# A change to a kernel

A Trainium2 kernel in Tile for eight cores. Each change is traced through the code before it is run; then its result is given, and at the end why.

## The inputs

From the reference program:

~~~python
kernel_name = 'mk_adj_resnorm_d4_adj_r2_29c656'
~~~

The reference program's inputs, by name, type and shape, before any split over the cores:

~~~text
x: bfloat16 [16, 512, 128]
adj: bfloat16 [512, 512]
L0_gnn_w3_w: bfloat16 [128, 256]
L0_gnn_w3_b: bfloat16 [128]
L0_gnn_u3_w: bfloat16 [128, 128]
L0_gnn_u3_b: bfloat16 [128]
L0_gnn_w4_w: bfloat16 [128, 256]
L0_gnn_w4_b: bfloat16 [128]
L0_gnn_w5_w: bfloat16 [128, 256]
L0_gnn_w5_b: bfloat16 [128]
L0_gnn_u5_w: bfloat16 [128, 128]
L0_gnn_u5_b: bfloat16 [128]
L1_gnn_Theta1: bfloat16 [640, 128]
L1_gnn_bias: bfloat16 [128]
L2_gnn_q: bfloat16 [128, 128]
L2_gnn_k: bfloat16 [128, 128]
L2_gnn_v: bfloat16 [128, 128]
L3_gnn_Ws: bfloat16 [3, 128, 128]
L3_gnn_bias: bfloat16 [128]
~~~

## The kernel

This version passes the check below.

~~~python
from concourse import mybir
from concourse.libnrt import PhysicalAddress, get_dma_mask_from_physical, logical_to_physical_core_id
from concourse.masks import make_identity
F32 = mybir.dt.float32
F16 = mybir.dt.float16
BF16 = mybir.dt.bfloat16
ACT = mybir.ActivationFunctionType
ALU = mybir.AluOpType
ENG = mybir.EngineType
P = 128
J = 4
N = 512
H = 256
NB = 2
STEPS = 5
EPS = 1e-5
CORES = 8
ARMS = 256
ORDER = ()
def input_shard_spec():
    return {"x": (("core_a", "core_b", "hbm"), None, None)}
class Plan:
    LAT = {"PE": 200.0, "ACT": 150.0, "DVE": 130.0, "POOL": 120.0}
    def __init__(self):
        self.ops = []
    def add(self, eng, dur, reads, writes, fn, bias=0.0):
        self.ops.append(([(eng, dur, fn)], list(reads), list(writes), bias))
    def either(self, variants, reads, writes, bias=0.0):
        self.ops.append((list(variants), list(reads), list(writes), bias))
    def graph(self):
        last_w, readers = {}, {}
        preds = [dict() for _ in self.ops]
        for i, (_, rd, wr, _) in enumerate(self.ops):
            def dep(k, kind):
                if k != i:
                    preds[i][k] = min(preds[i].get(k, 9), kind)
            for key in rd:
                if key in last_w:
                    dep(last_w[key], 0)
                readers.setdefault(key, []).append(i)
            for key in wr:
                if key in last_w:
                    dep(last_w[key], 1)
                for k in readers.get(key, ()):
                    dep(k, 2)
            for key in wr:
                last_w[key] = i
                readers[key] = []
        return preds
    def order(self):
        from heapq import heappush, heappop
        preds = self.graph()
        n = len(self.ops)
        succs = [[] for _ in range(n)]
        for i in range(n):
            for k, kind in preds[i].items():
                succs[k].append((i, kind))
        prio = [0.0] * n
        for i in range(n - 1, -1, -1):
            e, d, _ = self.ops[i][0][0]
            prio[i] = d + max((prio[k] + (self.LAT[e] if kind < 2 else 60.0) for k, kind in succs[i]), default=0.0)
        left = [len(p) for p in preds]
        free, end, eng = {}, [0.0] * n, [None] * n
        avail = [i for i in range(n) if not left[i]]
        out = []
        def ready(i, e):
            t = free.get(e, 0.0)
            for k, kind in preds[i].items():
                if eng[k] == e:
                    l = 0.0 if kind or e == "PE" else self.LAT[e]
                else:
                    l = 60.0 if kind == 2 else self.LAT[eng[k]]
                t = max(t, end[k] + l)
            return t
        while avail:
            c = [(ready(i, e), e, i, v) for i in avail for v, (e, _, _) in enumerate(self.ops[i][0])]
            t0 = min(x[0] for x in c)
            t, e, i, v = max((x for x in c if x[0] <= t0 + 1e-6), key=lambda x: (prio[x[2]] + self.ops[x[2]][3], -x[2]))
            avail.remove(i)
            eng[i] = e
            end[i] = free[e] = t + self.ops[i][0][v][1]
            out.append((i, v))
            for k, _ in succs[i]:
                left[k] -= 1
                if not left[k]:
                    avail.append(k)
        return out
def pe_t(n):
    return max(25.0, n / 1.95 + 2.5)
def act_t(n, aps=0, sb=False):
    return (93.0 if sb else 51.0) + 93.0 * aps + n / 1.2
def dve_t(n, acc=1, aps=0):
    return (65.0 + 57.0 * aps + n / acc) / 0.96
def kernel(tc, ins, outs):
    nc = tc.nc
    out = outs[0]
    v, s, g, pe = nc.vector, nc.scalar, nc.gpsimd, nc.tensor
    plan = Plan()
    add = plan.add
    with (
        tc.sbuf_pool(name="const", bufs=1) as cp,
        tc.sbuf_pool(name="work", bufs=2) as wp,
        tc.psum_pool(name="psum", bufs=1) as pp,
    ):
        tiles = {}
        def sb(name, shape, dt, tag=None):
            def get():
                if name not in tiles:
                    pool = wp if tag else cp
                    tiles[name] = pool.tile(shape, dt, tag=tag, name=name) if tag else pool.tile(shape, dt, name=name)
                return tiles[name]
            return get
        def ps(name, bank, dt=F32):
            def get():
                if name not in tiles:
                    tiles[name] = pp.tile([P, N], dt, tag="bank%d" % bank, name=name)
                return tiles[name]
            return get
        x_sb = cp.tile([P, NB, J, P], BF16, name="x_sb")
        a_nat = cp.tile([P, J, N], BF16, name="a_nat")
        w0 = cp.tile([P, 3, 256], BF16, name="w0")
        u0 = cp.tile([P, 2, P], BF16, name="u0")
        rows = cp.tile([1, 7, P], BF16, name="rows")
        th = cp.tile([P, 5, P], BF16, name="th")
        qkv = cp.tile([P, 3, P], BF16, name="qkv")
        ws = cp.tile([P, 3, P], BF16, name="ws")
        idb = cp.tile([P, P], BF16, name="idb")
        nidb = cp.tile([P, P], BF16, name="nidb")
        idh = cp.tile([P, P], F16, name="idh")
        noti = cp.tile([P, P], BF16, name="noti")
        cen = cp.tile([P, 3, P], BF16, name="cen")
        ones = cp.tile([P, N], BF16, name="ones")
        mhalf = cp.tile([P, J], F32, name="mhalf")
        scr = cp.tile([P, 2], F32, name="scr")
        mine = cp.tile([P, NB, J * P], BF16, name="mine")
        pieces = ((0, 0, N), (1, 0, H), (1, H, N))
        every = [cp.tile([P, CORES, hi - lo], BF16, name="every%d" % q) for q, (b, lo, hi) in enumerate(pieces)]
        adj_v = ins["adj"][:, :].rearrange("(p j) m -> p j m", j=J)
        x_v = ins["x"][:, :, :].rearrange("b (p j) f -> p b j f", j=J)
        for i in range(2):
            nc.sync.dma_start(out=a_nat[:, 2 * i:2 * i + 2, :], in_=adj_v[:, 2 * i:2 * i + 2, :])
        nc.scalar.dma_start(out=x_sb[:], in_=x_v)
        nc.scalar.dma_start(out=u0[:, 0, :], in_=ins["L0_gnn_u3_w"][:, :])
        for i, n in ((1, "L0_gnn_w4_w"), (0, "L0_gnn_w3_w"), (2, "L0_gnn_w5_w")):
            nc.sync.dma_start(out=w0[:, i, :], in_=ins[n][:, :])
        nc.scalar.dma_start(out=u0[:, 1, :], in_=ins["L0_gnn_u5_w"][:, :])
        v.memset(ones[:], 1.0)
        v.memset(mhalf[:], -0.5)
        make_identity(nc, idb[:])
        for i, n in enumerate(("L0_gnn_w3_b", "L0_gnn_u3_b", "L0_gnn_w4_b", "L0_gnn_w5_b", "L0_gnn_u5_b",
                               "L1_gnn_bias", "L3_gnn_bias")):
            g.dma_start(out=rows[:, i, :], in_=ins[n][:].rearrange("(o f) -> o f", o=1))
        nc.sync.dma_start(out=th[:], in_=ins["L1_gnn_Theta1"][:, :].rearrange("(k f) o -> f k o", f=P))
        for i, n in enumerate(("L2_gnn_q", "L2_gnn_k", "L2_gnn_v")):
            nc.sync.dma_start(out=qkv[:, i, :], in_=ins[n][:, :])
        nc.sync.dma_start(out=ws[:], in_=ins["L3_gnn_Ws"][:, :, :].rearrange("k f o -> f k o"))
        v.tensor_copy(idh[:], idb[:])
        v.tensor_scalar(nidb[:], idb[:], -1.0, None, ALU.mult)
        v.tensor_scalar(noti[:], idb[:], -1.0, 1.0, ALU.mult, ALU.add)
        for i, c in enumerate((1.0, 2.0, -1.0)):
            v.tensor_scalar(cen[:, i, :], idb[:], c, -c / P, ALU.mult, ALU.add)
        s.activation(scr[:, 0:1], mhalf[:, 0:1], ACT.Sigmoid)
        for e in every:
            g.memset(e[:], 0.0)
        warm = ps("warm", 7)
        for i in range(10):
            pe.matmul(warm()[:], ones[:, 0:P], ones[:], start=True, stop=True)
        AT = cp.tile([P, J, N], BF16, name="AT")
        a_v = a_nat[:].rearrange("p j (p2 j2) -> p j j2 p2", j2=J)
        def bk(i):
            return ("bank", i)
        def ev(n, o, i, rd, wr, acc=1, scale=None):
            aps = 0 if scale is None else 1
            plan.either([
                ("ACT", act_t(n, aps), (lambda: s.copy(o(), i())) if scale is None else
                 (lambda: s.activation(o(), i(), ACT.Copy, scale=scale()))),
                ("DVE", dve_t(n, acc, aps), (lambda: v.tensor_copy(o(), i())) if scale is None else
                 (lambda: v.tensor_scalar(o(), i(), scale(), None, ALU.mult)))], rd, wr)
        for j2 in range(J):
            t = ps("at%d" % j2, (0, 4, 1, 5)[j2], BF16)
            for j in range(J):
                add("PE", pe_t(P), [], [bk((0, 4, 1, 5)[j2])], lambda t=t, j=j, j2=j2: pe.transpose(
                    t()[:, j * P:(j + 1) * P], a_v[:, j, j2, :], idb[:]))
            ev(N, lambda j2=j2: AT[:, j2, :], lambda t=t: t()[:], [bk((0, 4, 1, 5)[j2])], [("AT", j2)], acc=2)
        W = cp.tile([P, 5, P], F16, name="W")
        wps = ps("wps", 2)
        def mm(o, l, r, start, stop, **kw):
            return lambda: pe.matmul(o(), l(), r(), start=start, stop=stop, **kw)
        def reg(t, a, b):
            return lambda: t()[:, a:b]
        def c_(ap):
            return lambda: ap
        for i in range(3):
            terms = [(w0[:, i, c * P:(c + 1) * P], idb) for c in range(2)]
            if i == 0:
                terms += [(w0[:, 1, c * P:(c + 1) * P], nidb) for c in range(2)]
            for k, (l, r) in enumerate(terms):
                add("PE", pe_t(P), [], [bk(2)], mm(reg(wps, i * P, (i + 1) * P), c_(l), c_(r[:]), k == 0, k == len(terms) - 1))
        add("PE", pe_t(P), [], [bk(2)], mm(reg(wps, 3 * P, 4 * P), c_(u0[:, 0, :]), c_(idb[:]), True, True))
        ev(N, c_(W[:, 0:4, :]), reg(wps, 0, N), [bk(2)], ["W"])
        wps2 = ps("wps2", 6)
        add("PE", pe_t(P), [], [bk(6)], mm(reg(wps2, 0, P), c_(u0[:, 1, :]), c_(idb[:]), True, True))
        b0 = cp.tile([P, 3], F32, name="b0")
        for c, rr in enumerate(((0, 1), (1, 2), (3, 4))):
            for k, r in enumerate(rr):
                add("PE", 25, [], [bk(6)], mm(reg(wps2, P + c, P + c + 1), c_(rows[:, r, :]), c_(ones[0:1, 0:1]), k == 0, k == 1))
        ev(P, c_(W[:, 4, :]), reg(wps2, 0, P), [bk(6)], ["W5"])
        add("ACT", act_t(3), [bk(6)], ["b0"], lambda: s.copy(b0[:], wps2()[:, P:P + 3]))
        xT0 = []
        for b in range(NB):
            bb = 4 * b + 3
            t = ps("xt0_%d" % b, bb, BF16)
            for j in range(J):
                add("PE", pe_t(P), [], [bk(bb)], lambda t=t, b=b, j=j: pe.transpose(
                    t()[:, j * P:(j + 1) * P], x_sb[:, b, j, :], idb[:]))
            d = cp.tile([P, N], F16, name="xT0_%d" % b)
            xT0.append(d)
            ev(N, lambda d=d: d[:], lambda t=t: t()[:], [bk(bb)], [("hT", b, 0), ("hT", b, 1)], acc=2)
        hT = [c_(xT0[b]) for b in range(NB)]
        htok = [c_(x_sb[:, b]) for b in range(NB)]
        HS = (slice(0, H), slice(H, N))
        yT, ytok = [None] * NB, [None] * NB
        def l0_step(b, t):
            last = t == STEPS - 1
            B = [4 * b + i for i in range(4)]
            id_ = "_%d_%d" % (b, t)
            h, hk = hT[b], htok[b]
            def w(nm, dt=F16, shape=(P, N)):
                return sb(nm + id_, list(shape), dt, tag="%s%d" % (nm, b))
            m = (ps("mA" + id_, B[0]), ps("mB" + id_, B[3]))
            pr = ps("pr" + id_, B[1])
            ph = (ps("phA" + id_, B[2]), ps("phB" + id_, B[3]))
            mT, r, rh, hv, z, hz, zv, hn = (w(n) for n in ("mT", "r", "rh", "hv", "z", "hz", "zv", "hn"))
            for j in range(J):
                for i, q in enumerate(HS):
                    add("PE", pe_t(H), [("htok", b, j // 2), ("AT", j)], [bk((B[0], B[3])[i])], lambda i=i, j=j, q=q: pe.matmul(
                        m[i]()[:, 0:H], hk()[:, j, :], AT[:, j, q], start=(j == 0), stop=(j == J - 1)))
            add("PE", pe_t(N), [("hT", b, 0), ("hT", b, 1), "W"], [bk(B[1])], lambda: pe.matmul(
                pr()[:], W[:, 3, :], h()[:], start=True, stop=True))
            for i, q in enumerate(HS):
                ev(H, lambda q=q: mT()[:, q], lambda i=i: m[i]()[:, 0:H], [bk((B[0], B[3])[i])], [("mT", b, i)])
            for i, q in enumerate(HS):
                add("PE", pe_t(H), [("mT", b, i)], [bk(B[1])], lambda i=i, q=q: pe.matmul(
                    pr()[:, q], W[:, 1, :], mT()[:, q], start=False, stop=True, skip_group_check=True))
            for i, q in enumerate(HS):
                add("PE", pe_t(H), [("mT", b, i)], [bk(B[2 + i])], lambda i=i, q=q: pe.matmul(
                    ph[i]()[:, 0:H], W[:, 2, :], mT()[:, q], start=True, stop=False))
            for i, q in enumerate(HS):
                add("ACT", act_t(H, 1), [bk(B[1]), "b0"], [("r", b, i)], lambda q=q: s.activation(
                    r()[:, q], pr()[:, q], ACT.Sigmoid, bias=b0[:, 1:2]))
                add("DVE", dve_t(H, 2), [("r", b, i), ("hT", b, i)], [("rh", b, i)], lambda q=q: v.tensor_mul(
                    rh()[:, q], r()[:, q], h()[:, q]))
                add("PE", pe_t(H), [("rh", b, i), "W5"], [bk(B[2 + i])], lambda i=i, q=q: pe.matmul(
                    ph[i]()[:, 0:H], W[:, 4, :], rh()[:, q], start=False, stop=True))
            add("PE", pe_t(N), [("mT", b, 0), ("mT", b, 1)], [bk(B[1])], lambda: pe.matmul(
                pr()[:], W[:, 0, :], mT()[:], start=False, stop=True, skip_group_check=True))
            add("ACT", act_t(N, 1), [bk(B[1]), "b0"], [("z", b), "sig"], lambda: s.activation(
                z()[:], pr()[:], ACT.Sigmoid, bias=b0[:, 0:1]))
            add("DVE", dve_t(N), [("z", b), ("hT", b, 0), ("hT", b, 1)], [("hz", b)], lambda: v.scalar_tensor_tensor(
                hz()[:], z()[:], 1.0, h()[:], ALU.subtract, ALU.mult))
            if last:
                yT[b] = sb("yT%d" % b, [P, N], F16)
            else:
                pt = (ps("ptA" + id_, B[1], F16), ps("ptB" + id_, B[2], F16))
                ht = w("htok", shape=(P, J, P))
            for i, q in enumerate(HS):
                add("ACT", act_t(H, 1), [bk(B[2 + i]), "b0"], [("hv", b, i)], lambda i=i, q=q: s.activation(
                    hv()[:, q], ph[i]()[:, 0:H], ACT.Tanh, bias=b0[:, 2:3]))
                add("DVE", dve_t(H, 2), [("z", b), ("hv", b, i)], [("zv", b, i)], lambda q=q: v.tensor_mul(
                    zv()[:, q], z()[:, q], hv()[:, q]))
                add("DVE", dve_t(H, 2), [("zv", b, i), ("hz", b)], [("hT", b, i)], lambda q=q: v.tensor_sub(
                    hn()[:, q], zv()[:, q], hz()[:, q]))
                if not last:
                    for j in range(2):
                        c = 2 * i + j
                        add("PE", pe_t(P), [("hT", b, i)], [bk(B[1 + i])], lambda i=i, j=j, c=c: pe.transpose(
                            pt[i]()[:, j * P:(j + 1) * P], hn()[:, c * P:(c + 1) * P], idh[:]))
                    ev(H, lambda i=i: ht()[:, 2 * i:2 * i + 2, :], lambda i=i: pt[i]()[:, 0:H], [bk(B[1 + i])], [("htok", b, i)], acc=2)
                else:
                    add("DVE", dve_t(H, 2), [("hT", b, i)], [("yT", b, i)], lambda q=q: v.tensor_add(
                        yT[b]()[:, q], hn()[:, q], xT0[b][:, q]))
            hT[b] = hn
            if not last:
                htok[b] = ht
        def rstd(b, nm, mv, keys):
            ve = sb("ve%s_%d" % (nm, b), [P, J], F32)
            rs = sb("rs%s_%d" % (nm, b), [P, J], F32)
            add("DVE", 71, keys, [("ve", b)], lambda: v.tensor_scalar(ve()[:], mv()[:, :, 1], EPS, None, ALU.add))
            add("POOL", 983, [("ve", b)], [("rs", b)],
                lambda: g.tensor_tensor(rs()[:], ve()[:], mhalf[:], ALU.pow), bias=1e6)
            return rs
        def moments(nm, j, b, src, keys, centred):
            mv = sb("mv%s_%d" % (nm, b), [P, J, 2], F32)
            st = sb("st%s_%d" % (nm, b), [P, J, 6], F32)
            jk = sb("jk%s_%d" % (nm, b), [P, J, P], F16)
            def dve():
                v.bn_stats(st()[:, j, :], src())
                v.bn_aggr(mv()[:, j, :], st()[:, j, :])
            var = [("DVE", dve_t(P) + 75, dve)]
            if centred:
                var.insert(0, ("ACT", 251, lambda: s.activation(jk()[:, j, :], src(), ACT.Square, scale=P ** -0.5, accum_out=mv()[:, j, 1:2])))
            plan.either(var, keys, [("mv", b, j)])
            return mv
        def horner(b, nm, yTt, ykeys, Wt, wkey, M, mkey, brow, banks, keep):
            cols = N if keep else 3 * P
            Ps = sb("P%s_%d" % (nm, b), [P, J, cols], F16)
            vv = sb("vv%s_%d" % (nm, b), [P, J, P], F16)
            pj = [ps("pp%s_%d_%d" % (nm, b, j), banks[j]) for j in range(J)]
            for j in range(J):
                add("PE", pe_t(N), [ykeys[j // 2], wkey], [bk(banks[j])], lambda j=j: pe.matmul(
                    pj[j]()[:], yTt()[:, j * P:(j + 1) * P], Wt[:].rearrange("p k o -> p (k o)"), start=True, stop=True))
                mv = moments(nm, j, b, lambda j=j: pj[j]()[:, 3 * P:N], [bk(banks[j])], True)
            rs = rstd(b, nm, mv, [("mv", b, j) for j in range(J)])
            for j in range(J):
                ev(cols, lambda j=j: Ps()[:, j, :], lambda j=j: pj[j]()[:, 0:cols], [bk(banks[j]), ("rs", b)], [("P", b, j)],
                   scale=lambda j=j: rs()[:, j:j + 1])
            vb, ob = (banks[0], banks[1]), (banks[2], banks[3])
            pv = [ps("pv%s_%d_%d" % (nm, b, i), vb[i]) for i in range(2)]
            po = [ps("po%s_%d_%d" % (nm, b, i), ob[i]) for i in range(2)]
            for i in range(2):
                add("PE", pe_t(H), ["brow"], [bk(ob[i])], lambda i=i: pe.matmul(
                    po[i]()[:, 0:H], ones[0:1, 0:P], brow, start=True, stop=False))
                add("PE", pe_t(H), [("P", b, 2 * i), ("P", b, 2 * i + 1)], [bk(ob[i])], lambda i=i: pe.matmul(
                    po[i]()[:, 0:H], idh[:], Ps()[:, 2 * i:2 * i + 2, 2 * P:3 * P], start=False, stop=False))
            for i in range(2):
                for j in range(J):
                    for jj in range(2):
                        j2 = 2 * i + jj
                        add("PE", pe_t(P), [("P", b, j), mkey], [bk(vb[i])], lambda i=i, j=j, jj=jj, j2=j2: pe.matmul(
                            pv[i]()[:, jj * P:(jj + 1) * P], M(j, j2), Ps()[:, j, 0:P],
                            start=(j == 0 and jj == 0), stop=(j == J - 1 and jj == 1), skip_group_check=True))
                add("DVE", dve_t(H), [bk(vb[i])] + [("P", b, j) for j in (2 * i, 2 * i + 1)], [("vv", b, i)], lambda i=i: v.tensor_add(
                    vv()[:, 2 * i:2 * i + 2, :], pv[i]()[:, 0:H].rearrange("p (j f) -> p j f", j=2), Ps()[:, 2 * i:2 * i + 2, P:2 * P]))
            for js in ((0, 1), (2, 3)):
                for i in range(2):
                    for j in js:
                        for jj in range(2):
                            j2 = 2 * i + jj
                            add("PE", pe_t(P), [("vv", b, j // 2), mkey], [bk(ob[i])], lambda i=i, j=j, jj=jj, j2=j2: pe.matmul(
                                po[i]()[:, jj * P:(jj + 1) * P], M(j, j2), vv()[:, j, :],
                                start=False, stop=(j == J - 1 and jj == 1)))
            return po, ob, Ps
        Tc = cp.tile([P, 4, P], F16, name="Tc")
        Sc = cp.tile([P, 4, P], F16, name="Sc")
        St = cp.tile([P, 3, P], F16, name="St")
        G = cp.tile([P, P], F16, name="G")
        qkT = cp.tile([P, 2, P], BF16, name="qkT")
        brow = cp.tile([1, 2, 2, P], F16, name="brow")
        bsum = cp.tile([1, 2], F32, name="bsum")
        a0d = cp.tile([P, J, P], BF16, name="a0d")
        at0d = cp.tile([P, J, P], BF16, name="at0d")
        dm = cp.tile([P, 4, J], F32, name="dm")
        ddg = cp.tile([P, J, P], F16, name="ddg")
        LT = cp.tile([P, J, N], F16, name="LT")
        def prep_weights(bank, nm, dst, key, groups):
            t = ps(nm, bank)
            add("POOL", 230, [], [key], lambda: g.tensor_copy(dst[:, 3, :], cen[:, 0, :]))
            for k, terms in enumerate(groups):
                for i, (c, r) in enumerate(terms):
                    add("PE", pe_t(P), [], [bk(bank)], mm(reg(t, k * P, (k + 1) * P), c_(cen[:, c, :]), c_(r), i == 0, i == len(terms) - 1))
            ev(384, c_(dst[:, 0:3, :]), reg(t, 0, 384), [bk(bank)], [key])
        def prep_weights2(bank, nm, dst, key, groups):
            t, t2 = ps(nm, bank), ps(nm + "2", bank)
            add("POOL", 230, [], [key], lambda: g.tensor_copy(dst[:, 3, :], cen[:, 0, :]))
            for k, terms in enumerate(groups):
                for i, (c, r) in enumerate(terms):
                    add("PE", pe_t(P), [], [bk(bank)], mm(reg(t, k * P, (k + 1) * P), c_(r), c_(cen[:, c, :]), i == 0, i == len(terms) - 1))
            ev(384, c_(St[:]), reg(t, 0, 384), [bk(bank)], [nm])
            for k in range(3):
                add("PE", pe_t(P), [nm], [bk(bank)], mm(reg(t2, k * P, (k + 1) * P), c_(St[:, k, :]), c_(cen[:, 0, :]), True, True))
            ev(384, c_(dst[:, 0:3, :]), reg(t2, 0, 384), [bk(bank)], [key])
        def prep_qk(bank):
            t, t2 = ps("qkt", bank, BF16), ps("gps", bank)
            for i in range(2):
                add("PE", pe_t(P), [], [bk(bank)], lambda i=i: pe.transpose(t()[:, i * P:(i + 1) * P], qkv[:, i, :], idb[:]))
            ev(H, c_(qkT[:]), reg(t, 0, H), [bk(bank)], ["qkT"])
            add("PE", pe_t(P), ["qkT"], [bk(bank)], mm(reg(t2, 0, P), c_(qkT[:, 0, :]), c_(qkT[:, 1, :]), True, True))
            ev(P, c_(G[:]), reg(t2, 0, P), [bk(bank)], ["G"])
        def prep_small():
            add("DVE", 200, [], ["bsum"], lambda: v.tensor_reduce(bsum[:, 0:1], rows[:, 6, :], mybir.AxisListType.X, ALU.add))
            add("DVE", 70, ["bsum"], ["bmean"], lambda: v.tensor_scalar(bsum[:, 1:2], bsum[:, 0:1], 1.0 / P, None, ALU.mult))
            for j in range(2):
                add("POOL", 230, [], ["brow"], lambda j=j: g.tensor_copy(brow[:, 0, j, :], rows[:, 5, :]))
                add("DVE", 160, ["bmean"], ["brow"], lambda j=j: v.tensor_scalar(brow[:, 1, j, :], rows[:, 6, :], bsum[:, 1:2], None, ALU.subtract))
            for j in range(J):
                add("POOL", 383, [], [("a0d", j)], lambda j=j: g.tensor_mul(a0d[:, j, :], a_v[:, j, j, :], noti[:]))
                add("POOL", 383, [("AT", j)], ["at0d"], lambda j=j: g.tensor_mul(at0d[:, j, :], AT[:, j, j * P:(j + 1) * P], noti[:]))
        def prep_deg(bank):
            t = ps("deg", bank)
            for j in range(J):
                for j2 in range(J):
                    l = at0d[:, j, :] if j == j2 else AT[:, j2, j * P:(j + 1) * P]
                    add("PE", 27, ["at0d", ("AT", j2)], [bk(bank)], mm(reg(t, j, j + 1), c_(l), c_(ones[:, 0:1]), j2 == 0, j2 == J - 1))
            add("DVE", 70, [bk(bank)], ["dmask"], lambda: v.tensor_scalar(dm[:, 0, :], t()[:, 0:J], 0.0, None, ALU.is_gt))
            add("DVE", 70, [bk(bank)], ["dsafe"], lambda: v.tensor_scalar(dm[:, 1, :], t()[:, 0:J], 1e-30, None, ALU.max))
            add("POOL", 983, ["dsafe"], ["dpow"], lambda: g.tensor_tensor(dm[:, 1, :], dm[:, 1, :], mhalf[:], ALU.pow))
            add("POOL", 150, ["dmask", "dpow"], ["dinv"], lambda: g.tensor_mul(dm[:, 2, :], dm[:, 1, :], dm[:, 0, :]))
            add("POOL", 150, ["dinv"], ["dneg"], lambda: g.tensor_scalar(dm[:, 3, :], dm[:, 2, :], -1.0, None, ALU.mult))
            for j in range(J):
                add("POOL", 492, ["dinv"], [("ddg", j)], lambda j=j: g.tensor_scalar(ddg[:, j, :], idh[:], dm[:, 2, j:j + 1], None, ALU.mult))
        def prep_lt(bank, j2):
            t = ps("lt%d" % j2, bank)
            for j in range(J):
                l = a0d[:, j, :] if j == j2 else a_v[:, j, j2, :]
                add("PE", pe_t(P), [("ddg", j), ("a0d", j)], [bk(bank)], mm(reg(t, j * P, (j + 1) * P), c_(l), c_(ddg[:, j, :]), True, True))
            add("ACT", act_t(N, 1), [bk(bank), "dneg"], ["LT"], lambda: s.activation(LT[:, j2, :], t()[:], ACT.Copy, scale=dm[:, 3, j2:j2 + 1]))
        prep_small()
        for t in range(STEPS):
            for b in range(NB):
                l0_step(b, t)
                k = NB * t + b
                if k == 0:
                    prep_weights(4 * b, "tps", Tc, "Tc", [[(1, th[:, 2, :]), (1, th[:, 4, :])], [(0, th[:, 1, :]), (0, th[:, 3, :])],
                                                          [(0, th[:, 0, :]), (2, th[:, 2, :]), (2, th[:, 4, :])]])
                elif k == 1:
                    prep_weights2(4 * b, "sps", Sc, "Sc", [[(1, ws[:, 2, :])], [(0, ws[:, 1, :])],
                                                          [(0, ws[:, 0, :]), (2, ws[:, 2, :]), (0, idb[:])]])
                elif k == 2:
                    prep_qk(4 * b)
                elif k == 3:
                    prep_deg(4 * b)
                elif 4 <= k < 8:
                    prep_lt(4 * b, k - 4)
        add("ACT", 1400, ["sig", ("hv", 0, 0), ("hv", 0, 1), ("hv", 1, 0), ("hv", 1, 1)], ["expset"], lambda: s.activation(scr[:, 1:2], mhalf[:, 0:1], ACT.Exp))
        x2, y2 = [None] * NB, [None] * NB
        for b in range(NB):
            B = [4 * b + i for i in range(4)]
            po, ob, Ps = horner(b, "1", yT[b], [("yT", b, 0), ("yT", b, 1)], Tc, "Tc", lambda j, j2: a_v[:, j, j2, :], "a",
                                brow[:, 0].rearrange("o j f -> o (j f)"), [B[0], B[3], B[1], B[2]], True)
            y = sb("y2_%d" % b, [P, J, P], F16)
            y2[b] = y
            for i in range(2):
                add("DVE", dve_t(H), [bk(ob[i]), ("P", b, 2 * i), ("P", b, 2 * i + 1)], [("y2", b, i)], lambda i=i, y=y, po=po, Ps=Ps: v.scalar_tensor_tensor(
                    y()[:, 2 * i:2 * i + 2, :], po[i]()[:, 0:H].rearrange("p (j f) -> p j f", j=2), 0.0,
                    Ps()[:, 2 * i:2 * i + 2, 3 * P:N], ALU.max, ALU.add))
                for j in (2 * i, 2 * i + 1):
                    mv = moments("2", j, b, lambda j=j, y=y: y()[:, j, :], [("y2", b, i)], False)
            rs = rstd(b, "2", mv, [("mv", b, j) for j in range(J)])
            x2[b] = sb("x2_%d" % b, [P, J, P], F16)
            for j in range(J):
                add("DVE", dve_t(P, 4, 2), [("y2", b, j // 2), ("mv", b, j), ("rs", b)], [("x2", b, j)], lambda b=b, j=j, y=y, mv=mv, rs=rs: v.tensor_scalar(
                    x2[b]()[:, j, :], y()[:, j, :], mv()[:, j, 0:1], rs()[:, j:j + 1], ALU.subtract, ALU.mult))
            pt = ps("pt2_%d" % b, B[0], F16)
            xT = sb("x2T_%d" % b, [P, N], F16)
            for j in range(J):
                add("PE", pe_t(P), [("x2", b, j)], [bk(B[0])], lambda j=j, b=b, pt=pt: pe.transpose(
                    pt()[:, j * P:(j + 1) * P], x2[b]()[:, j, :], idh[:]))
            ev(N, lambda xT=xT: xT()[:], lambda pt=pt: pt()[:], [bk(B[0])], [("x2T", b)], acc=2)
            py, px = ps("py_%d" % b, B[3]), ps("px_%d" % b, B[1])
            y2T = sb("y2T_%d" % b, [P, N], F16)
            xv = sb("xv_%d" % b, [P, J, P + 1], F16)
            add("PE", pe_t(N), [("x2T", b), "G"], [bk(B[3])], lambda py=py, xT=xT: pe.matmul(py()[:], G[:], xT()[:], start=True, stop=True))
            ev(N, lambda y2T=y2T: y2T()[:], lambda py=py: py()[:], [bk(B[3])], [("y2T", b)])
            add("POOL", 60, [], [("xv1", b)], lambda xv=xv: g.memset(xv()[:, :, P:P + 1], 1.0))
            for j in range(J):
                add("PE", pe_t(P), [("x2T", b)], [bk(B[1])], lambda j=j, px=px, xT=xT: pe.matmul(
                    px()[:, j * P:(j + 1) * P], xT()[:, j * P:(j + 1) * P], qkv[:, 2, :], start=True, stop=True))
            ev(N, lambda xv=xv: xv()[:, :, 0:P], lambda px=px: px()[:].rearrange("p (j f) -> p j f", j=J), [bk(B[1]), ("xv1", b)], [("xv", b)])
            E = sb("E_%d" % b, [P, J, N], F16)
            po = [ps("av_%d_%d" % (b, i), B[2 - i]) for i in range(2)]
            for j in range(J):
                sbk = B[0] if j % 2 == 0 else B[3]
                pS = ps("S_%d_%d" % (b, j), sbk)
                e = sb("e_%d_%d" % (b, j), [P, N], F16, tag="e%d" % b)
                add("PE", pe_t(N), [("x2T", b), ("y2T", b)], [bk(sbk)], lambda j=j, pS=pS, xT=xT, y2T=y2T: pe.matmul(
                    pS()[:], xT()[:, j * P:(j + 1) * P], y2T()[:], start=True, stop=True))
                add("ACT", act_t(N), [bk(sbk), "expset"], [bk(sbk)], lambda pS=pS: s.activation(
                    pS()[:], pS()[:], ACT.Tanh, scale=1.0 / (8.0 * 128.0 ** 0.5)))
                add("ACT", act_t(N), [bk(sbk), "expset"], [("e", b, j % 2)], lambda pS=pS, e=e: s.activation(e()[:], pS()[:], ACT.Exp, scale=8.0))
                add("DVE", dve_t(N, 2), [("e", b, j % 2)], [("E", b, j)], lambda j=j, E=E, e=e: v.tensor_mul(E()[:, j, :], e()[:], AT[:, j, :]))
                for i in range(2):
                    for nn in range(2):
                        n = 2 * i + nn
                        add("PE", pe_t(129), [("E", b, j), ("xv", b)], [bk(B[2 - i])], lambda i=i, j=j, nn=nn, n=n, po=po, E=E, xv=xv: pe.matmul(
                            po[i]()[:, nn * 129:(nn + 1) * 129], E()[:, j, n * P:(n + 1) * P], xv()[:, j, :],
                            start=(j == 0 and nn == 0), stop=(j == J - 1 and nn == 1), skip_group_check=True))
            y3 = sb("y3_%d" % b, [P, J, P], F16)
            rd = sb("rd_%d" % b, [P, J], F32)
            for i in range(2):
                add("DVE", 70, [bk(B[2 - i])], [("rd", b, i)], lambda i=i, rd=rd, po=po: v.reciprocal(
                    rd()[:, 2 * i:2 * i + 2], po[i]()[:, 0:258].rearrange("p (n c) -> p n c", n=2)[:, :, P]))
                for nn in range(2):
                    n = 2 * i + nn
                    add("DVE", dve_t(P, 1, 1), [bk(B[2 - i]), ("rd", b, i), ("x2", b, n)], [("y3", b, i)], lambda i=i, nn=nn, n=n, y3=y3, po=po, rd=rd, b=b: v.scalar_tensor_tensor(
                        y3()[:, n, :], po[i]()[:, nn * 129:nn * 129 + P], rd()[:, n:n + 1], x2[b]()[:, n, :], ALU.mult, ALU.add))
            pt = ps("pt3_%d" % b, B[0], F16)
            y3T = sb("y3T_%d" % b, [P, N], F16)
            for j in range(J):
                add("PE", pe_t(P), [("y3", b, j // 2)], [bk(B[0])], lambda j=j, y3=y3, pt=pt: pe.transpose(
                    pt()[:, j * P:(j + 1) * P], y3()[:, j, :], idh[:]))
            ev(N, lambda y3T=y3T: y3T()[:], lambda pt=pt: pt()[:], [bk(B[0])], [("y3T", b)], acc=2)
            po, ob, _ = horner(b, "3", y3T, [("y3T", b), ("y3T", b)], Sc, "Sc", lambda j, j2: LT[:, j, j2 * P:(j2 + 1) * P], "LT",
                               brow[:, 1].rearrange("o j f -> o (j f)"), [B[3], B[2], B[1], B[0]], False)
            def row(j, po=po):
                return lambda: po[j // 2]()[:, (j % 2) * P:(j % 2 + 1) * P]
            for j in range(J):
                mv = moments("4", j, b, row(j), [bk(ob[j // 2])], True)
            rs = rstd(b, "4", mv, [("mv", b, j) for j in range(J)])
            for j in range(J):
                ev(P, c_(mine[:, b, j * P:(j + 1) * P]), row(j), [bk(ob[j // 2]), ("rs", b)], [("out", b, j // 2)],
                   scale=lambda j=j, rs=rs: rs()[:, j:j + 1])
        def send(sems, key, sem, dst, src):
            for arm in tc.SwitchCoreId([ENG.Pool], n=ARMS):
                rank = arm.logical % CORES
                me = arm.pa.phys
                root = logical_to_physical_core_id(arm.logical - rank, arm.node_id_4)
                if rank:
                    pa = PhysicalAddress.from_phys(root, node_id=arm.node_id_4)
                    sems[0].remote_dma(dst(rank), src, remote_sem=sems[0].sems[sem], pid=pa.pnc, routing_id=pa.rid,
                                       dma_engine_mask=get_dma_mask_from_physical(me, root))
                else:
                    sems[0].wait_entry_barrier(synchronizes=[every[sem][:]])
                    total = sum(bin(get_dma_mask_from_physical(logical_to_physical_core_id(arm.logical + r, arm.node_id_4), root)).count("1")
                                for r in range(1, CORES))
                    sems[0].wait_inc(sems[0].sems[sem], total, acquire=[every[sem][:]])
        cc = []
        for q, (b, lo, hi) in enumerate(pieces):
            add("POOL", 1000, [("out", b, i) for i in range(2) if lo <= i * H < hi], [("sent", q)],
                lambda q=q, b=b, lo=lo, hi=hi: send(cc, ("sent", q), q, lambda r: every[q][:, r, :], mine[:, b, lo:hi]))
        order = ORDER or plan.order()
        with tc.collective(replica_groups=[list(range(CORES))], shared_outs=[e[:] for e in every], sems=3) as c:
            cc.append(c)
            with tc.manual_schedule(engines={ENG.PE, ENG.DVE, ENG.Activation, ENG.Pool}):
                for i, k in order:
                    plan.ops[i][0][k][2]()
        ov = out[:, :, :].rearrange("(r b) (p j) f -> p b r (j f)", b=NB, j=J)
        for q, (b, lo, hi) in enumerate(pieces):
            nc.scalar.dma_start(out=ov[:, b, 0, lo:hi], in_=mine[:, b, lo:hi])
            nc.sync.dma_start(out=ov[:, b, 1:CORES, lo:hi], in_=every[q][:, 1:CORES, :])
~~~

## The check

Each version is built for the chip and then run in the instruction-level simulator with its race detector on. The run must end, and the outputs must be finite and agree with the reference within bounds. A version can fail by a data race, a semaphore race, a deadlock, NaN or inf, wrong values, a read of memory that it has not written, or a refusal by the build. The simulator fills memory that was never written with NaN and refuses most reads of bytes that still belong to an earlier tile. Tile gives a tile its slot at its first write; tiles of one tag take their slots in the order in which the code first writes them, while other ready work may be reordered; a deadlock over slots is found when the kernel is built.

## Change 1, to the kernel above

~~~diff
--- before.py
+++ after.py
@@ -16,7 +16,38 @@
 EPS = 1e-5
 CORES = 8
 ARMS = 256
-ORDER = ()
+ORDER = [(int(w[:-1]), "ab".index(w[-1])) for w in (
+    "5a 6a 10a 11a 15a 16a 0a 1a 39a 40a 41a 42a 44a 45a 46a 43b 47a 48a 7a 17a 18a 2a 3a 8a 12a 19a 13a 557a 4b 61a 144a 30a 9a 64a 63a 55a 20a "
+    "21a 22a 14a 23a 739a 108a 57a 66a 65a 24a 99a 25a 26a 27a 59a 28a 68a 70a 29b 67a 56a 69a 109a 111a 58a 72a 73b 31a 32a 33a 34a 35a 36a 71a "
+    "51a 49a 37a 74a 60a 38a 75a 50a 113a 115a 52a 81a 62a 76a 77a 118b 100a 78a 53a 110a 112a 82a 114a 54a 84a 79a 122a 117b 83a 85a 80a 116a "
+    "121a 93a 145a 146a 86a 119a 120a 87a 147a 148a 149a 101a 102a 126a 94a 103a 104a 105a 88a 106a 123a 95a 89a 107a 96a 97a 127a 129a 124a 150a "
+    "90a 91a 98b 128a 125a 130a 92b 151a 152a 153a 163a 132a 156a 131a 158a 160a 138a 162a 155a 154a 157a 133a 159a 165b 161a 134a 164a 169a 139a "
+    "135a 136a 168a 140a 166a 137b 167a 141a 142a 204a 173a 143b 197a 199a 170a 201a 174a 203a 196a 171a 198a 206a 200a 176a 172a 202a 177a 210a "
+    "175a 205b 191a 192a 179a 232a 233a 234a 178a 209a 207a 193a 208a 235a 236a 185a 237a 238a 239a 240a 241a 180a 242a 243a 244a 245a 246a 247a "
+    "194a 211a 181a 249a 214a 248a 182a 186a 183a 250a 212a 195a 217a 187a 184a 213a 215a 188a 218a 189a 257a 259a 190b 265a 251a 220a 261a 255a "
+    "219a 263a 258a 260a 266a 252a 262a 264a 254a 221a 216a 268a 267b 270a 226a 253a 222a 269a 271a 227a 256a 223a 275a 224a 293a 294a 228a 295a "
+    "225a 296a 276a 229a 230a 272a 306a 231b 299a 297a 301a 273a 303a 278a 274a 305a 279a 298a 300a 308b 302a 304a 281a 277a 280a 312a 307a 287a "
+    "334a 335a 282a 309a 310a 283a 311a 336a 288a 316a 337a 284a 285a 289a 313a 286b 290a 338a 291a 317a 319a 314a 339a 292b 318a 320a 315a 341a "
+    "343a 345a 328a 347a 321a 340a 322a 342a 344a 346a 348a 329a 323a 349a 375a 376a 330a 377a 352a 324a 350a 351a 378a 325a 353a 354a 331a 332a "
+    "326a 357a 333b 355a 327a 360a 358a 379a 388a 380a 359a 361a 382a 384a 386a 356a 381a 369a 389b 383a 385a 363a 362a 387a 416a 417a 418a 390a "
+    "419a 391a 393a 370a 420a 394a 364a 392a 371a 365a 395a 372a 373a 366a 398a 367a 396a 368a 401a 399a 374a 397a 429a 402a 400a 421a 423a 404a "
+    "422a 403a 425a 424a 410a 426a 428a 427a 405a 431a 411a 406a 430a 435a 412a 407a 408a 434a 413a 409b 414a 432a 433a 415b 453a 455a 436a 457a "
+    "459a 454a 439a 456a 437a 458a 462b 460a 442a 440a 438a 463b 466a 443a 441a 461a 464a 449a 465a 444a 467a 445a 471a 450a 446a 468a 451a 447a "
+    "474a 452a 472a 492a 475a 469a 490a 448a 470a 493a 488a 476a 477a 486a 473a 489a 487b 491a 478a 481a 494a 479a 495a 485a 482a 480a 483a 670a "
+    "484a 668a 499b 672a 674a 498a 496b 502a 497a 500a 503a 673b 504a 505a 675a 669b 513a 514a 506a 507a 671b 508a 509a 510a 511a 501a 676a 515a "
+    "512a 516a 517a 677a 518a 519a 520a 522a 526a 521a 523a 524a 525a 527a 528a 529a 534a 535a 536a 678a 537a 530a 531a 532a 541a 533a 680a 538a "
+    "686a 687a 542a 679a 682a 539a 540a 681a 695a 543a 696a 697a 698a 699a 700a 688a 544a 689a 690a 691a 545a 692a 693a 701a 702a 684a 694a 685a "
+    "683a 703a 704a 705a 708a 709a 548a 710a 711a 716a 546a 706a 707a 712a 713a 547a 714a 715a 550a 549a 717a 718a 551a 720a 552a 719a 553a 723a "
+    "554a 722a 724a 555a 721a 558a 559a 560a 556a 725a 561a 726a 562a 727a 571a 563a 572a 564a 728a 729a 573a 732a 730a 733a 731a 734a 565a 587a "
+    "574a 735a 588a 579a 736b 566a 580a 740a 741a 737a 567a 589a 568a 575a 738b 576a 569a 570a 577a 578a 581a 742a 743a 590a 745a 582a 753a 746a "
+    "744b 583a 584a 591a 592a 754a 585a 586a 593a 595a 594a 596a 747a 598a 597a 755a 599a 761a 600a 601a 602a 762a 769a 748a 603a 604a 756a 770a "
+    "749a 750a 751a 605b 752a 757a 758a 763a 759a 760a 610a 606a 771a 764a 608a 611a 612a 772a 607a 767a 768a 765a 609b 613a 766a 775a 776a 773a "
+    "774a 614a 780a 777a 615a 781a 778a 779a 782a 783a 784a 618a 785a 786a 616a 787b 620a 617a 794a 792a 619a 790a 793b 788a 795a 791b 621a 624a "
+    "789a 625a 626a 627a 628a 629a 630a 796a 631a 633a 634a 797a 635a 632a 636a 637a 638a 639a 640a 622a 642a 641a 643a 623a 646a 647a 648a 649a "
+    "654a 800a 798b 655a 656a 657a 644a 645a 650a 799a 651a 661b 652a 653a 802a 660b 806a 807a 658a 815a 816a 801b 803a 659a 808a 809a 810a 811a "
+    "817a 818a 662a 804a 812a 663a 813a 805a 819a 814a 820a 821a 822a 823a 828a 829a 824a 825a 826a 664a 666b 827a 832a 833a 834a 665a 667b 835a "
+    "830a 831a 836a 841a 840b 837a 838a 850a 839a 842a 843b 844a 845a 846a 848b 849b 847b 852a 851a "
+).split()]
 def input_shard_spec():
     return {"x": (("core_a", "core_b", "hbm"), None, None)}
 class Plan:
@@ -147,9 +178,11 @@
         v.memset(ones[:], 1.0)
         v.memset(mhalf[:], -0.5)
         make_identity(nc, idb[:])
+        for e in every:
+            g.memset(e[:, 1:CORES, :].rearrange("p r f -> p (r f)").bitcast(F32), 0.0)
         for i, n in enumerate(("L0_gnn_w3_b", "L0_gnn_u3_b", "L0_gnn_w4_b", "L0_gnn_w5_b", "L0_gnn_u5_b",
                                "L1_gnn_bias", "L3_gnn_bias")):
-            g.dma_start(out=rows[:, i, :], in_=ins[n][:].rearrange("(o f) -> o f", o=1))
+            (nc.sync if i < 5 else g).dma_start(out=rows[:, i, :], in_=ins[n][:].rearrange("(o f) -> o f", o=1))
         nc.sync.dma_start(out=th[:], in_=ins["L1_gnn_Theta1"][:, :].rearrange("(k f) o -> f k o", f=P))
         for i, n in enumerate(("L2_gnn_q", "L2_gnn_k", "L2_gnn_v")):
             nc.sync.dma_start(out=qkv[:, i, :], in_=ins[n][:, :])
@@ -160,10 +193,8 @@
         for i, c in enumerate((1.0, 2.0, -1.0)):
             v.tensor_scalar(cen[:, i, :], idb[:], c, -c / P, ALU.mult, ALU.add)
         s.activation(scr[:, 0:1], mhalf[:, 0:1], ACT.Sigmoid)
-        for e in every:
-            g.memset(e[:], 0.0)
         warm = ps("warm", 7)
-        for i in range(10):
+        for i in range(7):
             pe.matmul(warm()[:], ones[:, 0:P], ones[:], start=True, stop=True)
         AT = cp.tile([P, J, N], BF16, name="AT")
         a_v = a_nat[:].rearrange("p j (p2 j2) -> p j j2 p2", j2=J)
@@ -179,7 +210,7 @@
         for j2 in range(J):
             t = ps("at%d" % j2, (0, 4, 1, 5)[j2], BF16)
             for j in range(J):
-                add("PE", pe_t(P), [], [bk((0, 4, 1, 5)[j2])], lambda t=t, j=j, j2=j2: pe.transpose(
+                add("PE", pe_t(P), [("in", "a", j // 2)], [bk((0, 4, 1, 5)[j2])], lambda t=t, j=j, j2=j2: pe.transpose(
                     t()[:, j * P:(j + 1) * P], a_v[:, j, j2, :], idb[:]))
             ev(N, lambda j2=j2: AT[:, j2, :], lambda t=t: t()[:], [bk((0, 4, 1, 5)[j2])], [("AT", j2)], acc=2)
         W = cp.tile([P, 5, P], F16, name="W")
@@ -195,15 +226,15 @@
             if i == 0:
                 terms += [(w0[:, 1, c * P:(c + 1) * P], nidb) for c in range(2)]
             for k, (l, r) in enumerate(terms):
-                add("PE", pe_t(P), [], [bk(2)], mm(reg(wps, i * P, (i + 1) * P), c_(l), c_(r[:]), k == 0, k == len(terms) - 1))
-        add("PE", pe_t(P), [], [bk(2)], mm(reg(wps, 3 * P, 4 * P), c_(u0[:, 0, :]), c_(idb[:]), True, True))
+                add("PE", pe_t(P), [("in", "w0")], [bk(2)], mm(reg(wps, i * P, (i + 1) * P), c_(l), c_(r[:]), k == 0, k == len(terms) - 1))
+        add("PE", pe_t(P), [("in", "w0")], [bk(2)], mm(reg(wps, 3 * P, 4 * P), c_(u0[:, 0, :]), c_(idb[:]), True, True))
         ev(N, c_(W[:, 0:4, :]), reg(wps, 0, N), [bk(2)], ["W"])
         wps2 = ps("wps2", 6)
-        add("PE", pe_t(P), [], [bk(6)], mm(reg(wps2, 0, P), c_(u0[:, 1, :]), c_(idb[:]), True, True))
+        add("PE", pe_t(P), [("in", "w0")], [bk(6)], mm(reg(wps2, 0, P), c_(u0[:, 1, :]), c_(idb[:]), True, True))
         b0 = cp.tile([P, 3], F32, name="b0")
         for c, rr in enumerate(((0, 1), (1, 2), (3, 4))):
             for k, r in enumerate(rr):
-                add("PE", 25, [], [bk(6)], mm(reg(wps2, P + c, P + c + 1), c_(rows[:, r, :]), c_(ones[0:1, 0:1]), k == 0, k == 1))
+                add("PE", 25, [("in", "rows")], [bk(6)], mm(reg(wps2, P + c, P + c + 1), c_(rows[:, r, :]), c_(ones[0:1, 0:1]), k == 0, k == 1))
         ev(P, c_(W[:, 4, :]), reg(wps2, 0, P), [bk(6)], ["W5"])
         add("ACT", act_t(3), [bk(6)], ["b0"], lambda: s.copy(b0[:], wps2()[:, P:P + 3]))
         xT0 = []
@@ -211,7 +242,7 @@
             bb = 4 * b + 3
             t = ps("xt0_%d" % b, bb, BF16)
             for j in range(J):
-                add("PE", pe_t(P), [], [bk(bb)], lambda t=t, b=b, j=j: pe.transpose(
+                add("PE", pe_t(P), [("in", "x")], [bk(bb)], lambda t=t, b=b, j=j: pe.transpose(
                     t()[:, j * P:(j + 1) * P], x_sb[:, b, j, :], idb[:]))
             d = cp.tile([P, N], F16, name="xT0_%d" % b)
             xT0.append(d)
@@ -357,14 +388,14 @@
             add("POOL", 230, [], [key], lambda: g.tensor_copy(dst[:, 3, :], cen[:, 0, :]))
             for k, terms in enumerate(groups):
                 for i, (c, r) in enumerate(terms):
-                    add("PE", pe_t(P), [], [bk(bank)], mm(reg(t, k * P, (k + 1) * P), c_(cen[:, c, :]), c_(r), i == 0, i == len(terms) - 1))
+                    add("PE", pe_t(P), [("in", "th")], [bk(bank)], mm(reg(t, k * P, (k + 1) * P), c_(cen[:, c, :]), c_(r), i == 0, i == len(terms) - 1))
             ev(384, c_(dst[:, 0:3, :]), reg(t, 0, 384), [bk(bank)], [key])
         def prep_weights2(bank, nm, dst, key, groups):
             t, t2 = ps(nm, bank), ps(nm + "2", bank)
             add("POOL", 230, [], [key], lambda: g.tensor_copy(dst[:, 3, :], cen[:, 0, :]))
             for k, terms in enumerate(groups):
                 for i, (c, r) in enumerate(terms):
-                    add("PE", pe_t(P), [], [bk(bank)], mm(reg(t, k * P, (k + 1) * P), c_(r), c_(cen[:, c, :]), i == 0, i == len(terms) - 1))
+                    add("PE", pe_t(P), [("in", "ws")], [bk(bank)], mm(reg(t, k * P, (k + 1) * P), c_(r), c_(cen[:, c, :]), i == 0, i == len(terms) - 1))
             ev(384, c_(St[:]), reg(t, 0, 384), [bk(bank)], [nm])
             for k in range(3):
                 add("PE", pe_t(P), [nm], [bk(bank)], mm(reg(t2, k * P, (k + 1) * P), c_(St[:, k, :]), c_(cen[:, 0, :]), True, True))
@@ -372,18 +403,18 @@
         def prep_qk(bank):
             t, t2 = ps("qkt", bank, BF16), ps("gps", bank)
             for i in range(2):
-                add("PE", pe_t(P), [], [bk(bank)], lambda i=i: pe.transpose(t()[:, i * P:(i + 1) * P], qkv[:, i, :], idb[:]))
+                add("PE", pe_t(P), [("in", "qkv")], [bk(bank)], lambda i=i: pe.transpose(t()[:, i * P:(i + 1) * P], qkv[:, i, :], idb[:]))
             ev(H, c_(qkT[:]), reg(t, 0, H), [bk(bank)], ["qkT"])
             add("PE", pe_t(P), ["qkT"], [bk(bank)], mm(reg(t2, 0, P), c_(qkT[:, 0, :]), c_(qkT[:, 1, :]), True, True))
             ev(P, c_(G[:]), reg(t2, 0, P), [bk(bank)], ["G"])
         def prep_small():
-            add("DVE", 200, [], ["bsum"], lambda: v.tensor_reduce(bsum[:, 0:1], rows[:, 6, :], mybir.AxisListType.X, ALU.add))
+            add("DVE", 200, [("in", "rows")], ["bsum"], lambda: v.tensor_reduce(bsum[:, 0:1], rows[:, 6, :], mybir.AxisListType.X, ALU.add))
             add("DVE", 70, ["bsum"], ["bmean"], lambda: v.tensor_scalar(bsum[:, 1:2], bsum[:, 0:1], 1.0 / P, None, ALU.mult))
             for j in range(2):
-                add("POOL", 230, [], ["brow"], lambda j=j: g.tensor_copy(brow[:, 0, j, :], rows[:, 5, :]))
+                add("POOL", 230, [("in", "rows")], ["brow"], lambda j=j: g.tensor_copy(brow[:, 0, j, :], rows[:, 5, :]))
                 add("DVE", 160, ["bmean"], ["brow"], lambda j=j: v.tensor_scalar(brow[:, 1, j, :], rows[:, 6, :], bsum[:, 1:2], None, ALU.subtract))
             for j in range(J):
-                add("POOL", 383, [], [("a0d", j)], lambda j=j: g.tensor_mul(a0d[:, j, :], a_v[:, j, j, :], noti[:]))
+                add("POOL", 383, [("in", "a", j // 2)], [("a0d", j)], lambda j=j: g.tensor_mul(a0d[:, j, :], a_v[:, j, j, :], noti[:]))
                 add("POOL", 383, [("AT", j)], ["at0d"], lambda j=j: g.tensor_mul(at0d[:, j, :], AT[:, j, j * P:(j + 1) * P], noti[:]))
         def prep_deg(bank):
             t = ps("deg", bank)
~~~

### Trace

1. Hunks, in diff order.
   - `ORDER` becomes a fixed list of (op, variant) pairs. It sets issue order on PE, DVE, Activation and Pool, and the order of first writes in tags `bank0`..`bank7`, `e0`, `e1` and the `l0_step` work tags.
   - The memsets of `every` move up, skip rank 0, and are seen as F32.
   - `rows[:, 0:5]` loads go from Pool's queue to SP's.
   - The old memset is removed, and warm matmuls drop from 10 to 7 in bank 7.
   - Keys `("in", ...)` are added to read lists.

2. Added keys. No op has `("in", ...)` in its write list, so `graph()` only appends readers. `order()` is not called, because `order = ORDER or plan.order()` takes the non-empty list. The keys change nothing in the emitted code.

3. Does the list's numbering match the ops? Counts:
   - AT 0-19, W 20-29, wps2 30-38, xT0 39-48, `prep_small` 49-62.
   - A non-last `l0_step` has 36 ops: k=0 63-98, Tc 99-107; k=1 108-143, Sc 144-154; k=2 155-190, qk 191-195; k=3 196-231, deg 232-256; k=4 257-292, lt 293-297; k=5 298-333, lt 334-338; k=6 339-374, lt 375-379; k=7 380-415, lt 416-420.
   - The last steps have 32 ops: 421-452 and 453-484. Exp is 485.
   - Each tail has 182 ops: 486-667 and 668-849. Sends are 850-852.
   
   The list uses numbers up to 852 and ends with 852, 851, so the numbering fits.

4. Does a `b` land on an op with one variant? 4, 29, 43 are `ev`; 73, 117, 118, 165, 205, 267, 308, 389, 462, 463 are mT copies; 92, 98, 137, 143, 190, 231, 286, 292, 333, 409, 415 are htok copies; 487, 609, 660, 661, 669, 671, 673, 791, 793, 840, 843 are centred moments, where `var.insert(0, ...)` makes index 1 DVE. 496, 499, 605, 666, 667, 736, 738, 744, 787, 798, 801, 846-849 are `ev`. All have two variants.

5. First trip, k=0. Is each producer listed before its reader, and each bank drained before reuse?
   - 4b precedes 63 (bank 0, AT0); 43b precedes 64 (bank 3); 9a precedes 65 and 66; 14a precedes 67 and 68; 19a precedes 70.
   - 29b and 14a precede 71, which starts bank 1. 72 follows 69 and 73b follows 70.
   - 81 stands before 78. Both only read bank 1 and follow 74 and 75, and 84, the accumulating write, follows both. The intended r-then-z use of `pr` survives.
   - 93 follows 83 and 87 follows 80; 96 (bank 2) follows 87 and 90 (bank 1) follows 85. Closed.

6. Middle trips.
   - k=1: 116, 119, 120, then 126 and 123, then 129. 135 (bank 5) follows 130 and 141 (bank 6) follows 132.
   - k=2: 155 (bank 0) follows 107, and 156 (bank 3) follows 93 and 92b. 191 follows 164, and 194 follows 193.
   - deg: 232 (bank 4) follows 205b and the four `at0d` ops 56, 58, 60, 62. 249 and 248 precede 298, the next bank 4 user. 250, 251, 252 run in order.
   - lt0: 293-296 need ddg; 253-256 are all listed before. 297 follows 252 and precedes 339. lt1 is 334-338, then 380; lt2 375-379, then 421; lt3 416-420, then 453. No bank tile is written while an older one still has a later use.

7. Last trips and tail, b=0.
   - 452 precedes 492 and 490; 448 precedes 488 and 486. Moments 487, 489, 491, 493 precede 494.
   - 499b precedes 502 (bank 2), 498 precedes 500 (bank 1). 501 comes late, yet before 522, and after 496b and 497. 512 follows 511, and 521 follows 520.
   - 541 follows 537, 538 follows 533. 554 follows 550-553; 562 follows 557 and 558-561.
   - Bank 2 of `av`: 567 (start), 568, 575, 576, 583, 584, 591, 592, then 595. Bank 1: 569, 570, 577, 578, 585, 586, 593, 594, then 598. The one clearing matmul is first in each bank.
   - Second horner: 607, 609, 611, 613 before 614; 618 before 620, 619 before 622; 642 follows 621 and 632; 654 follows 641; 661 follows 657 and 658 follows 653; 662 follows all four.

8. Tag `e0`, two buffers. Is there a slot cycle? First writes go 573 (e1), 565 (e0), 589 (e3), 581 (e2). Before 589 both readers, 574 and 566, are listed, so either slot can be released without a later instruction. For `e1`: 755/747 are followed by 748 and 756 before 763 and 771. No cycle.

9. Tail b=1. 480 precedes 670 and 668, 484 precedes 672 and 674. 678-681 precede 684 and 695; 694 precedes 704; 715 precedes 720 and 719 precedes 723. 736b, 738b, 744b follow their matmuls. 749 starts bank 6 after 723, 751 starts bank 5 after 744b; 774 precedes 777, 776 precedes 780. 835 precedes 841 and 840; 839 precedes 842 and 843. 844 follows the four.

10. Sends. 850 follows 664-667; 852 (b=1, half 1) follows 848b and 849b; 851 follows 846b and 847b. Piece 2 is sent before piece 1, identically on every core, and each piece has its own `sems[0].sems[sem]`, so increments do not mix.

11. Memset. `e[:, 1:CORES, :]` is 7x512 or 7x256 contiguous bf16, so F32 gives 1792 or 896 words; offsets 1024 and 512 bytes are multiples of 4. Pool into SBUF is legal. Is rank 0's part read? The final store reads `every[q][:, 1:CORES, :]`, and remote writes use `dst(rank)` with rank at least 1. `every[sem][:]` in `synchronizes` and `acquire` names the whole tile; whether that counts as a data read is not printed. The memset still precedes the collective.

12. Rows. SP and Pool DMAs write distinct rows of one tile and Tile emits the waits to readers 31-36, 49, 51. The Trainium skill says DMA issuers share the same engines, so moving queues alters only issue time. `rows` is BF16 as before; no cast is added by changing queue. SP is not in the manual engine set.

13. Warm. Seven start=True matmuls into bank 7, never read; 44 follows.

14. Weighing. No dependency is reversed in the listed order, and no bank or slot needs a later release. The riskiest new access is the partly unwritten `every`, closed by the store's `1:CORES`. The expectation is a pass, with leftover risk in how the whole-tile collective operands are treated.

Verdict before the run: it passes the check (chance of passing: 88 in 100).

### Result

The version passed the check.

## Why change 1 passed

A near version failed with a data race:

~~~text
concourse.bass_interp.WorkerRaceCondition: Worker process crashed during simulation: 1 (exit code 1)
Worker 1 raised bass_rust.RaceCondition: Multi-core race on every0_120: prior op issued by core 0, current op issued by core 2 (detected on core 0)
WRITE(every0_120) without proper synchronization with prior op WRITE(every0_120) which is core 0 Pool instruction #15, but this WRITE is only synchronized with core 0 Pool instructions through #4.
Prior Instruction I-186 :  PL Memset wait:S[DMAHOSTGEN0_88]>=16 out=[dt.bfloat16@every0_120_set:[[4096, 128], [1, 4096]]] mode=Const constant=0  update:S[Pool_88]++1 layer=timed_kernel
[cut]
~~~

From that version to this one (the hunks that bear on the fault; one other is left out):

~~~diff
--- before.py
+++ after.py
@@ -179,7 +179,9 @@
         v.memset(mhalf[:], -0.5)
         make_identity(nc, idb[:])
+        for e in every:
+            g.memset(e[:, 1:CORES, :].rearrange("p r f -> p (r f)").bitcast(F32), 0.0)
         for i, n in enumerate(("L0_gnn_w3_b", "L0_gnn_u3_b", "L0_gnn_w4_b", "L0_gnn_w5_b", "L0_gnn_u5_b",
                                "L1_gnn_bias", "L3_gnn_bias")):
-            g.dma_start(out=rows[:, i, :], in_=ins[n][:].rearrange("(o f) -> o f", o=1))
+            (nc.sync if i < 5 else g).dma_start(out=rows[:, i, :], in_=ins[n][:].rearrange("(o f) -> o f", o=1))
         nc.sync.dma_start(out=th[:], in_=ins["L1_gnn_Theta1"][:, :].rearrange("(k f) o -> f k o", f=P))
         for i, n in enumerate(("L2_gnn_q", "L2_gnn_k", "L2_gnn_v")):
@@ -435,6 +437,4 @@
             add("ACT", act_t(N, 1), [bk(bank), "dneg"], ["LT"], lambda: s.activation(LT[:, j2, :], t()[:], ACT.Copy, scale=dm[:, 3, j2:j2 + 1]))
         prep_small()
-        for e in every:
-            add("POOL", 0.42 * e.shape[1] * e.shape[2], [], ["every"], lambda e=e: g.memset(e[:, :, :].rearrange("p r f -> p (r f)"), 0.0))
         for t in range(STEPS):
             for b in range(NB):
~~~

The near version broke at the zeroing of `every`, which is memory that peers write. In this version `g.memset(e[:, 1:CORES, :]...` stands before `with tc.collective(...)`, which names the tiles in `shared_outs=[e[:] for e in every]`. Core 0's zeros are therefore earlier than the collective's entry, and `remote_dma` writes from peers come after it. The version before the change protected its `g.memset(e[:], 0.0)` in the same way.

The near version made the zeroing a plan op, `add("POOL", ..., ["every"], lambda e=e: g.memset(...))`. Plan ops are emitted inside the collective. No send lists the key `"every"`, and a local key could not order another core anyway. Nor could `acquire=[every[sem][:]]` in `wait_inc`: it holds back core 0's own later accesses of the tile, not the peer's write reported here. The message says the same: a Pool memset of `every0`, `[[4096, 128], [1, 4096]]` (8 x 512 elements per partition), instruction #15 on core 0, against a write issued by core 2 that is ordered only through #4. That write is likely core 2's `remote_dma` of piece 0; the message does not name the instruction. The deciding rule, that a peer's write needs an order with this core's earlier write, comes from the message; the entry code is not printed.

The rest holds: the listed ids 0 to 852 fit the ops, and producers precede readers.

The trace in hindsight. The forecast was right. Step 11's "The memset still precedes the collective" decided it, but in passing. Step 14 then named "the partly unwritten `every`" as the riskiest access and never asked what orders a peer's write after the zeros.

Step 10 is false in "851 follows 846b and 847b": the list has `846a` and `847b`. The order claimed there does hold. Step 4 makes the same slip when its range `846-849` counts 846 among the `b` entries; 846 does have two variants, so its conclusion stands. Step 12 says too much with "alters only issue time": a load moved from Pool to SP also gets its descriptors from hardware instead of the Q7 cores, with a different first-byte latency. Its list of readers also leaves out 52, 53 and 54. Neither point touches correctness, since Tile emits the waits. The op counts, the banks and the 1792 and 896 words recount correctly.

Step 11 left open whether `synchronizes` and `acquire` on the whole tile count as reads of rank 0's unwritten part. For `acquire` the answer is no: `wait_inc` executes nothing by default and only declares a count that core 0's later accesses wait for. For `synchronizes` the run reported no such read, which settles it for the simulator only. The entry handshake rests on lines that are not printed.

To carry over. When the clearing of a buffer that peers write by remote DMA is moved, check that it is still issued before the collective that shares the buffer is entered; a local dependency key inside the collective does not order other cores' writes.
